# A change to a kernel

A Trainium2 kernel in raw Bass. Each change is traced through the code before it is run; then its result is given, and at the end why.

## The inputs

From the reference program:

~~~python
kernel_name = 'mk_rec_standalone_d1_rec_r8_047c03'
~~~

The reference program's inputs, by name, type and shape:

~~~text
r_dense: float32 [512, 13]
r_sparse: int32 [512, 26]
L0_rec_tables: float32 [26, 1250, 32]
L0_rec_lin_sparse_w: float32 [26, 1250]
L0_rec_lin_dense_w: float32 [13]
L0_rec_conv1_w: float32 [128, 676]
L0_rec_conv1_b: float32 [128]
L0_rec_conv2_w: float32 [128, 1664]
L0_rec_conv2_b: float32 [128]
L0_rec_cin_w: float32 [128, 1]
L0_rec_cin_b: float32 [1]
L0_rec_W1: float32 [845, 1024]
L0_rec_b1: float32 [1024]
L0_rec_W2: float32 [1024, 512]
L0_rec_b2: float32 [512]
L0_rec_W3: float32 [512, 256]
L0_rec_b3: float32 [256]
L0_rec_deep_w: float32 [256, 1]
L0_rec_deep_b: float32 [1]
L0_rec_bias: float32 [1]
~~~

## The kernel

This version passes the check below.

~~~python
from contextlib import ExitStack
import concourse.bass as bass
from concourse import mybir
F32 = mybir.dt.float32
F32R = mybir.dt.float32r
I32 = mybir.dt.int32
U32 = mybir.dt.uint32
ALU = mybir.AluOpType
ACT = mybir.ActivationFunctionType
AX = mybir.AxisListType
P = 128
B, M, V, E, ND = 512, 26, 1250, 32, 13
ROW = E + 1
HALF = 64
CH = 512
CB = CH // E
PB = 2 * CB
NPAIR = B // PB
GM = P // PB
NG = M // GM
ML = M - NG * GM
GJ = NG + 1
NPR = M * (M + 1) // 2
UT = 3
UK = NPR // UT
T2 = M * HALF // P
XLO = 32
XK = XLO + M
D1, D2, D3 = 1024, 512, 256
K1, K2, K3 = 7, D1 // P, D2 // P
K1_LAST = ML * E + ND
WP = 512
DENSE_AT = 96
RX = 3
GSEM = 4
RING = 3
RP = 3
COPIED = (2, 3, 6, 7, 10, 11)
SPREAD = tuple(t for t in range(T2) if t not in COPIED)
NC, NS = len(COPIED), len(SPREAD)
RC = 5
LAY_AT = 3
GROUPS = ((0, 1, 2, 3), (4, 5, 6, 7), (8, 9, 10, 11), (12,))
SUMS_IN = ({1: ((1, 0), (1, 1)), 2: ((1, 2),)},
           {0: ((1, 0), (1, 1)), 1: ((1, 2),), 3: ((2, 0),)},
           {0: ((1, 1), (1, 2)), 3: ((2, 0), (2, 1))},
           {0: ((1, 2),), 2: ((2, 0),), 3: ((2, 1),)})
L1_IN = ({2: 0, 3: 1}, {1: 0, 2: 1}, {1: 0, 2: 1}, {0: 0, 1: 1})
X_LOW_AT, TURN_AT, FOLD1_AT, PIECE_AT = (12, 11, 9, 5), (9, 9, 9, 9), (5, 5, 7, 7), 11
WARM = 60
C_B1, C_B2, C_B3, C_DEEP, C_CB1, C_CB2, C_CIN1, C_CIN2, C_AUX, C_END = 0, 8, 12, 14, 16, 17, 18, 20, 22, 23
SMALL_AT = 0
IND_AT = SMALL_AT + C_END
W1A_AT = IND_AT + PB
W1B_AT = W1A_AT + UT * P
FIX_AT = W1B_AT + UT * P
SEL1_AT = FIX_AT + UT * M
CONST = SEL1_AT + NPR
def build(nc, idx, table, dense_t, const, w2, mlp1, mlp2, mlp3, sel2, laid, out):
    with ExitStack() as ctx:
        top = [nc.sbuf_base]
        def space(n):
            at = (top[0] + 63) // 64 * 64
            top[0] = at + n
            assert top[0] <= nc.sbuf_usable_end, top[0]
            return at
        def sb(name, shape, dt=F32, at=None):
            n = 4
            for k in shape[1:]:
                n *= k
            return nc.alloc_sbuf_tensor_at(name, shape, dt, offset=space(n) if at is None else at)
        def ps(name, shape, dt=F32):
            return ctx.enter_context(nc.psum_tensor(name, shape, dt))
        def sem(name):
            return ctx.enter_context(nc.semaphore(name))
        const_sb = sb("const_sb", [P, CONST])
        small_sb = const_sb[:, SMALL_AT:IND_AT]
        ind_sb = const_sb[:, IND_AT:W1A_AT]
        w1a_sb = const_sb[0:UK, W1A_AT:W1B_AT].rearrange("p (u o) -> p u o", u=UT)
        w1b_sb = const_sb[0:UK, W1B_AT:FIX_AT].rearrange("p (u o) -> p u o", u=UT)
        fix_sb = const_sb[0:UK, FIX_AT:SEL1_AT].rearrange("p (u m) -> p u m", u=UT)
        sel1_f = const_sb[:, SEL1_AT:CONST].rearrange("p (u k) -> p u k", u=UT)
        aux = sb("aux", [P, B])
        lin = sb("lin", [P, NPAIR])
        lin16 = sb("lin16", [NPAIR, PB])
        lin_row = sb("lin_row", [1, B])
        row_sb = sb("row_sb", [1, B])
        fold = sb("fold", [P, 2, NPAIR, CB])
        m1_hi = sb("m1_hi", [P, K1, D1], F32R)
        m1_lo = sb("m1_lo", [P, K1, D1], F32R)
        wpiece = [sb(f"wpiece{k}", [P, WP]) for k in range(2)]
        res1 = [sb(f"res1_{k}", [P, CH]) for k in range(2)]
        res2 = [sb(f"res2_{k}", [P, CH]) for k in range(2)]
        at_a = space(2 * K1 * B * 4)
        sq = [sb(f"sq{k}", [P, UT, 2, CH], F32, at_a + k * UT * 2 * CH * 4) for k in range(2)]
        xt_hi = sb("xt_hi", [P, K1, B], F32R, at_a)
        xt_lo = sb("xt_lo", [P, K1, B], F32R, at_a + K1 * B * 4)
        at_c = space(0)
        xk = [sb(f"xk{k}", [P, 2, CH]) for k in range(2)]
        at_prod = space(0)
        prod = [sb(f"prod{k}", [P, 2, CH]) for k in range(RP)]
        copied = [sb(f"copied{k}", [P, 2, CH]) for k in range(RC)]
        raw = [sb(f"raw{k}", [P, CH]) for k in range(RX)]
        x = [sb(f"x{k}", [P, CH], F32R) for k in range(RX)]
        w1_sb = sb("w1_sb", [UK, UT, P])
        w2_sb = sb("w2_sb", [P, T2, HALF])
        sel1_sb = sb("sel1_sb", [P, UT, UK], F32R)
        sel2_sb = sb("sel2_sb", [P, T2, P], F32R)
        emb = sb("emb", [P, NPAIR, GJ, ROW])
        xt = sb("xt", [P, K1, B])
        idx_sb = sb("idx_sb", [P, 2, NPAIR, GJ], I32)
        wrap = sb("wrap", [P, NPAIR, GJ])
        inside = sb("inside", [P, NPAIR, GJ])
        clamped = sb("clamped", [P, NPAIR, GJ])
        rows = sb("rows", [P, NPAIR, GJ], U32)
        end_c = top[0]
        sel2_f = sb("sel2_f", [P, T2, P], F32, at_prod)
        top[0] = at_c
        m2_hi = sb("m2_hi", [P, K2, D2], F32R)
        m2_lo = sb("m2_lo", [P, K2, D2], F32R)
        m3_hi = sb("m3_hi", [P, K3, D3], F32R)
        m3_lo = sb("m3_lo", [P, K3, D3], F32R)
        h1_hi = sb("h1_hi", [P, K2, B], F32R)
        h1_lo = sb("h1_lo", [P, K2, B], F32R)
        hf = [sb(f"hf{k}", [P, B]) for k in range(2)]
        h3 = sb("h3", [P, 2, B])
        top[0] = max(top[0], end_c)
        h2_hi, h2_lo = xt_hi, xt_lo
        ring = [ps(f"ring{k}", [P, 2, CH]) for k in range(RING)]
        conv = [ps(f"conv{k}", [P, CH]) for k in range(2)]
        row_ps = conv[(NPAIR - 1) % 2]
        idx_in, const_in, w2_in = sem("idx_in"), sem("const_in"), sem("w2_in")
        sel_in, dense_in = sem("sel_in"), sem("dense_in")
        piece_in = [sem("piece_in0"), sem("piece_in1")]
        piece_hi, piece_lo = sem("piece_hi"), sem("piece_lo")
        idx_step, zeroed, raw_zero = sem("idx_step"), sem("zeroed"), sem("raw_zero")
        rows_in = [sem(f"rows_in{k}") for k in range(GSEM)]
        laid_in = [sem(f"laid_in{k}") for k in range(RX)]
        raw_in = [sem(f"raw_in{k}") for k in range(RX)]
        copy_in = [sem(f"copy_in{k}") for k in range(RC)]
        sel_done = sem("sel_done")
        w1_step, fix_done = sem("w1_step"), sem("fix_done")
        x_hi_done, x_lo_done = sem("x_hi_done"), sem("x_lo_done")
        sums_done, sq_done = sem("sums_done"), sem("sq_done")
        l1_done, l1_read, xk_ready = sem("l1_done"), sem("l1_read"), sem("xk_ready")
        spread_done, prod_done, main_done = sem("spread_done"), sem("prod_done"), sem("main_done")
        l2_read, fold1_done, fold2_done = sem("l2_read"), sem("fold1_done"), sem("fold2_done")
        turned, xt_hi_done, xt_lo_done = sem("turned"), sem("xt_hi_done"), sem("xt_lo_done")
        lin_step, lin_done, lin_copied, lin_in = sem("lin_step"), sem("lin_done"), sem("lin_copied"), sem("lin_in")
        mlp_done, tanh_done = sem("mlp_done"), sem("tanh_done")
        h_hi_done, h_lo_done = sem("h_hi_done"), sem("h_lo_done")
        row_done, row_read, out_done = sem("row_done"), sem("row_read"), sem("out_done")
        NTILE = NPAIR * T2
        KW = 2 * K1
        PIECES = KW + K2 + K3 // 2
        ROWS = 16 * GJ
        LAID, RAW = 32, 32
        MLP_BANKS = [conv[NPAIR % 2][:, :], ring[0][:, 0, :]]
        MT = [D1 // P, D2 // P, D3 // P]
        HT = sum(MT)
        def piece(k):
            if k < KW:
                n, at = P if k // 2 < K1 - 1 else K1_LAST, k % 2 * WP
                return (wpiece[k % 2][0:n, :], mlp1[k // 2 * P:k // 2 * P + n, at:at + WP],
                        m1_hi[0:n, k // 2, at:at + WP], m1_lo[0:n, k // 2, at:at + WP])
            if k < KW + K2:
                j = k - KW
                return (wpiece[k % 2][:, :], mlp2[j * P:(j + 1) * P, :], m2_hi[:, j, :], m2_lo[:, j, :])
            j = 2 * (k - KW - K2)
            return (wpiece[k % 2][:, :].rearrange("p (k n) -> p k n", k=2),
                    mlp3[j * P:(j + 2) * P, :].rearrange("(k p) n -> p k n", p=P),
                    m3_hi[:, j:j + 2, :], m3_lo[:, j:j + 2, :])
        slot_of, freed_by = {}, {}
        def sums_in(i, g):
            return [(i + ahead, u) for ahead, u in SUMS_IN[min(i, 3)].get(g, ()) if i + ahead < NPAIR]
        def spreads_in(i, g):
            if g + 1 < len(GROUPS):
                return [T2 * i + t for t in GROUPS[g + 1] if t in SPREAD]
            return [T2 * (i + 1) + t for t in GROUPS[0] if t in SPREAD and i + 1 < NPAIR]
        def spreads_up_to(r):
            return NS * (r // T2) + SPREAD.index(r % T2) + 1
        def copies_up_to(r):
            return NC * (r // T2) + COPIED.index(r % T2) + 1
        def tile_of_copy(n):
            return T2 * (n // NC) + COPIED[n % NC]
        def tile_of_spread(n):
            return T2 * (n // NS) + SPREAD[n % NS]
        def prod_of(r):
            if r % T2 in COPIED:
                return copied[(copies_up_to(r) - 1) % RC]
            return prod[(spreads_up_to(r) - 1) % RP]
        def enter(entry, order=[]):
            slot_of[entry] = len(order) % RING
            freed_by[entry] = order[-RING] if len(order) >= RING else None
            order.append(entry)
        for u in range(UT):
            enter(("sums", 0, u))
        for r in spreads_in(-1, len(GROUPS) - 1):
            enter(("spread", r))
        for i in range(NPAIR):
            for g in range(len(GROUPS)):
                for r in spreads_in(i, g):
                    enter(("spread", r))
                for j, u in sums_in(i, g):
                    enter(("sums", j, u))
        def l1_bank(i, c):
            return conv[1 if (i, c) == (0, 1) else i % 2]
        def sums_bank(i, u):
            return ring[slot_of["sums", i, u]]
        def spread_bank(r):
            return ring[slot_of["spread", r]]
        block = ctx.enter_context(nc.Block())
        @block.sync
        def _(sp):
            def load_piece(k):
                if k >= 2:
                    sp.wait_ge(piece_lo, k - 1)
                dst, src, _, _ = piece(k)
                sp.dma_start(dst, src).then_inc(piece_in[k % 2], 16)
            def lay_out(i):
                sp.wait_ge(rows_in[i % GSEM], ROWS * (i // GSEM + 1))
                sp.dma_start(laid[i, 0:NG * GM, :].rearrange("(j m) (b e) -> (m b) j e", m=GM, e=E),
                             emb[:, i, 0:NG, 0:E]).then_inc(laid_in[i % RX], 16)
                sp.dma_start(laid[i, NG * GM:M, :].rearrange("m (b e) -> (m b) e", e=E),
                             emb[0:ML * PB, i, NG, 0:E]).then_inc(laid_in[i % RX], 16)
            def fetch(i):
                sp.wait_ge(laid_in[i % RX], LAID * (i // RX + 1))
                if i < RX:
                    sp.wait_ge(raw_zero, i + 1)
                else:
                    sp.wait_ge(x_lo_done, 2 * (i - RX + 1))
                for c in range(2):
                    sp.dma_start(raw[i % RX][HALF * c:HALF * c + M, :], laid[i, :, c * CH:(c + 1) * CH])\
                      .then_inc(raw_in[i % RX], 16)
            def copy(n):
                r = tile_of_copy(n)
                i, t = r // T2, r % T2
                if n >= RC:
                    sp.wait_ge(main_done, tile_of_copy(n - RC) + 1)
                sp.wait_ge(laid_in[i % RX], LAID * (i // RX + 1))
                for k in range(2):
                    sp.dma_start(copied[n % RC][HALF * k:HALF * (k + 1), :, :].rearrange("p c n -> p (c n)"),
                                 laid[i, 2 * t + k, :].partition_broadcast(HALF)).then_inc(copy_in[n % RC], 16)
            sp.dma_start(idx_sb[:, :, :, :], idx).then_inc(idx_in, 16)
            sp.dma_start(const_sb[:, :], const).then_inc(const_in, 16)
            sp.dma_start(sel2_f[:, :, :], sel2).then_inc(sel_in, 16)
            sp.dma_start(w2_sb[:, :, :], w2).then_inc(w2_in, 16)
            lay_out(0)
            fetch(0)
            for n in range(RC):
                copy(n)
            lay_out(1)
            fetch(1)
            sp.wait_ge(zeroed, 1)
            sp.dma_start(aux[DENSE_AT:DENSE_AT + ND, :], dense_t).then_inc(dense_in, 16)
            sp.dma_start(xt[ML * E:K1_LAST, K1 - 1, :], dense_t).then_inc(dense_in, 16)
            for i in range(NPAIR):
                if i < KW:
                    load_piece(i)
                for k in range(NC):
                    n = NC * i + RC + k
                    if n < NC * NPAIR:
                        copy(n)
                    if i == 0 and k == 1:
                        lay_out(2)
                        fetch(2)
                    if k == (NC - 1 if i < 2 else LAY_AT) and i + RX < NPAIR:
                        lay_out(i + RX)
                if i + RX < NPAIR:
                    fetch(i + RX)
            for k in range(KW, PIECES):
                load_piece(k)
            sp.wait_ge(lin_copied, 1)
            sp.dma_start(lin_row[:, :], lin16[:, :]).then_inc(lin_in, 16)
            sp.wait_ge(row_read, 1)
            sp.dma_start(out.rearrange("(a b) -> a b", a=1), row_sb[:, :]).then_inc(out_done, 16)
            sp.wait_ge(out_done, 16)
        @block.gpsimd
        def _(pool):
            def gather(i):
                if i:
                    pool.wait_ge(laid_in[(i - 1) % RX], LAID * ((i - 1) // RX + 1))
                if i >= GSEM:
                    pool.wait_ge(rows_in[i % GSEM], ROWS * (i // GSEM))
                for j in range(GJ):
                    n = P if j < NG else ML * PB
                    pool.indirect_dma_start(
                        out=emb[0:n, i, j, :], out_offset=None, in_=table,
                        in_offset=bass.IndirectOffsetOnAxis(ap=rows[0:n, i, j:j + 1], axis=0),
                    ).then_inc(rows_in[i % GSEM], 16)
            def split_piece(k):
                src, _, hi, lo = piece(k)
                pool.wait_ge(piece_in[k % 2], 16 * (k // 2 + 1))
                nc.gpsimd.tensor_copy(hi, src).then_inc(piece_hi, 1)
                pool.wait_ge(piece_hi, k + 1)
                nc.gpsimd.tensor_tensor(lo, src, hi.bitcast(F32), ALU.subtract).then_inc(piece_lo, 1)
            for k in range(RX):
                nc.gpsimd.memset(raw[k][:, :], 0.0).then_inc(raw_zero, 1)
            pool.wait_ge(idx_step, 5)
            for i in range(NPAIR):
                gather(i)
            for k in range(K1):
                n = P if k < K1 - 1 else K1_LAST
                pool.wait_ge(xt_hi_done, k + 1)
                nc.gpsimd.tensor_tensor(xt_lo[0:n, k, :], xt[0:n, k, :], xt_hi[0:n, k, :].bitcast(F32),
                                        ALU.subtract).then_inc(xt_lo_done, 1)
            pool.wait_ge(main_done, NTILE)
            pool.wait_ge(lin_done, 1)
            for k in range(KW, PIECES):
                split_piece(k)
        @block.tensor
        def _(pe):
            def slot_free(*entry):
                last = freed_by[entry]
                if last is None:
                    return
                if last[0] == "spread":
                    pe.wait_ge(prod_done, last[1] + 1)
                else:
                    pe.wait_ge(sq_done, 2 * (UT * last[1] + last[2]) + 2)
            def sums_of(i, u):
                if u == 0:
                    pe.wait_ge(x_lo_done, 2 * (i + 1))
                slot_free("sums", i, u)
                for c in range(2):
                    at = HALF * c
                    mm = nc.tensor.matmul(sums_bank(i, u)[0:UK, c, :], sel1_sb[at:at + XK, u, :],
                                          x[i % RX][at:at + XK, :], start=True, stop=True)
                mm.then_inc(sums_done, 1)
            def layer1(i, c):
                if i and c == 0:
                    pe.wait_ge(l1_read, 2 * i)
                if i > 1 and c == 0:
                    pe.wait_ge(l2_read, i - 1)
                if i and c:
                    pe.wait_ge(l1_read, 2 * i + 1)
                for u in range(UT):
                    pe.wait_ge(sq_done, 2 * (UT * i + u) + c + 1)
                    mm = nc.tensor.matmul(l1_bank(i, c)[:, :], w1_sb[:, u, :], sq[i % 2][0:UK, u, c, :],
                                          start=(u == 0), stop=(u == UT - 1))
                mm.then_inc(l1_done, 1)
            def spread_tile(r):
                i, t = r // T2, r % T2
                if t == 0:
                    pe.wait_ge(x_lo_done, 2 * (i + 1))
                slot_free("spread", r)
                for c in range(2):
                    at = HALF * c
                    mm = nc.tensor.matmul(spread_bank(r)[:, c, :], sel2_sb[at:at + XK, t, :],
                                          x[i % RX][at:at + XK, :], start=True, stop=True)
                mm.then_inc(spread_done, 1)
            def main(r):
                i, t = r // T2, r % T2
                if t == 0:
                    pe.wait_ge(l1_read, 2 * (i + 1))
                pe.wait_ge(prod_done, r + 1)
                for c in range(2):
                    mm = nc.tensor.matmul(conv[i % 2][c * HALF:(c + 1) * HALF, :], w2_sb[:, t, :], prod_of(r)[:, c, :],
                                          start=(t == 0), stop=(t == T2 - 1))
                mm.then_inc(main_done, 1)
            pe.wait_ge(const_in, 16)
            pe.wait_ge(w1_step, 2)
            for u in range(UT):
                mm = nc.tensor.matmul(conv[0][0:M, 0:P], fix_sb[:, u, :], w1a_sb[:, u, :],
                                      start=(u == 0), stop=(u == UT - 1))
            mm.then_inc(fix_done, 1)
            pe.wait_ge(sel_done, 1)
            for k in range(WARM):
                nc.tensor.matmul(conv[1][0:UK, 0:2 * UK], sel1_sb[:, 0, :], sel1_sb[:, 0:2, :].rearrange("p u k -> p (u k)"),
                                 start=True, stop=True)
            for u in range(UT):
                sums_of(0, u)
            pe.wait_ge(sel_done, 2)
            spread_tile(0)
            spread_tile(1)
            pe.wait_ge(w1_step, 4)
            layer1(0, 0)
            layer1(0, 1)
            pe.wait_ge(w2_in, 16)
            for i in range(NPAIR):
                for g, tiles_now in enumerate(GROUPS):
                    for r in spreads_in(i, g):
                        spread_tile(r)
                    for j, u in sums_in(i, g):
                        sums_of(j, u)
                    for t in tiles_now:
                        main(T2 * i + t)
                    if g in L1_IN[min(i, 3)] and i + 1 < NPAIR:
                        layer1(i + 1, L1_IN[min(i, 3)][g])
            pe.wait_ge(lin_step, 1)
            nc.tensor.matmul(ring[1][0:NPAIR, 1, 0:PB], lin[:, :], ind_sb[:, :], start=True, stop=False)
            nc.tensor.matmul(ring[1][0:NPAIR, 1, 0:PB], emb[0:ML * PB, :, NG, E], ind_sb[0:ML * PB, :],
                             start=False, stop=True).then_inc(lin_done, 1)
            pe.wait_ge(xt_lo_done, K1)
            pe.wait_ge(l2_read, NPAIR - 1)
            n = 0
            for layer, (hi, lo, kt, xh, xl) in enumerate((
                    (m1_hi, m1_lo, K1, xt_hi, xt_lo), (m2_hi, m2_lo, K2, h1_hi, h1_lo),
                    (m3_hi, m3_lo, K3, h2_hi, h2_lo))):
                before = sum(MT[:layer])
                pe.wait_ge(piece_lo, (KW, KW + K2, PIECES)[layer])
                for mt in range(MT[layer]):
                    if n >= 2:
                        pe.wait_ge(tanh_done, n - 1)
                    for k in range(kt):
                        if layer and mt == 0:
                            pe.wait_ge(h_lo_done, before - kt + k + 1)
                        r = K1_LAST if layer == 0 and k == K1 - 1 else P
                        for j, (w, h) in enumerate(((hi, xh), (lo, xh), (hi, xl))):
                            mm = nc.tensor.matmul(MLP_BANKS[n % 2], w[0:r, k, mt * P:(mt + 1) * P],
                                                  h[0:r, k, :], start=(k == 0 and j == 0),
                                                  stop=(k == kt - 1 and j == 2))
                    mm.then_inc(mlp_done, 1)
                    n += 1
                if layer == 0:
                    pe.wait_ge(fold1_done, NPAIR)
                    pe.wait_ge(fold2_done, NPAIR)
                    pe.wait_ge(dense_in, 32)
                    pe.wait_ge(l2_read, NPAIR)
                    nc.tensor.matmul(row_ps[0:1, :], small_sb[:, C_AUX:C_AUX + 1], aux[:, :], start=True, stop=False)
                    by_c = row_ps[0:1, :].rearrange("p (i c b) -> p c i b", c=2, b=CB)
                    for k, col in enumerate((C_CIN1, C_CIN2)):
                        for c in range(2):
                            nc.tensor.matmul(by_c[:, c], small_sb[:, col + c:col + c + 1],
                                             fold[:, k, :, :], start=False, stop=False, skip_group_check=True)
            for k in range(D3 // P):
                pe.wait_ge(tanh_done, HT - D3 // P + k + 1)
                mm = nc.tensor.matmul(row_ps[0:1, :], small_sb[:, C_DEEP + k:C_DEEP + k + 1], h3[:, k, :],
                                      start=False, stop=(k == D3 // P - 1))
            mm.then_inc(row_done, 1)
        @block.scalar
        def _(act):
            def x_high(i):
                act.wait_ge(raw_in[i % RX], RAW * (i // RX + 1))
                if i < RX:
                    act.wait_ge(zeroed, 2 + i)
                else:
                    act.wait_ge(spread_done, NS * (i - RX + 1))
                nc.scalar.activation(x[i % RX][0:DENSE_AT, :], raw[i % RX][0:DENSE_AT, :], ACT.Copy)\
                  .then_inc(x_hi_done, 1)
            def squares(i, u):
                act.wait_ge(sums_done, UT * i + u + 1)
                if i >= 2 and u == 0:
                    act.wait_ge(l1_done, 2 * (i - 1))
                for c in range(2):
                    nc.scalar.activation(sq[i % 2][0:UK, u, c, :], sums_bank(i, u)[0:UK, c, :], ACT.Square)\
                      .then_inc(sq_done, 1)
            def sigmoid(i, c):
                bank = l1_bank(i, c)
                act.wait_ge(l1_done, 2 * i + c + 1)
                if c == 0 and i >= 2:
                    act.wait_ge(prod_done, T2 * (i - 1))
                    act.wait_ge(fold1_done, i - 1)
                for q in range(2):
                    nc.scalar.activation(xk[i % 2][q * HALF:(q + 1) * HALF, c, :], bank[0:HALF, :], ACT.Sigmoid,
                                         bias=small_sb[0:HALF, C_CB1:C_CB1 + 1]).then_inc(xk_ready, 1)
                nc.scalar.activation(res1[i % 2][c * HALF:(c + 1) * HALF, :], bank[HALF:P, :], ACT.Sigmoid,
                                     bias=small_sb[HALF:P, C_CB1:C_CB1 + 1]).then_inc(l1_read, 1)
            def sigmoid2(i):
                act.wait_ge(main_done, T2 * (i + 1))
                if i >= 2:
                    act.wait_ge(fold2_done, i - 1)
                nc.scalar.activation(res2[i % 2][:, :], conv[i % 2][:, :], ACT.Sigmoid,
                                     bias=small_sb[:, C_CB2:C_CB2 + 1]).then_inc(l2_read, 1)
            def piece_high(k):
                src, _, hi, _ = piece(k)
                act.wait_ge(piece_in[k % 2], 16 * (k // 2 + 1))
                nc.scalar.activation(hi, src, ACT.Copy).then_inc(piece_hi, 1)
            act.wait_ge(zeroed, 1)
            nc.scalar.activation(row_sb[0:1, 0:1], aux[0:1, 0:1], ACT.Sigmoid)
            act.wait_ge(const_in, 16)
            nc.scalar.activation(sel1_sb[:, :, :], sel1_f[:, :, :], ACT.Copy).then_inc(sel_done, 1)
            act.wait_ge(sel_in, 16)
            nc.scalar.activation(sel2_sb[:, :, :], sel2_f[:, :, :], ACT.Copy).then_inc(sel_done, 1)
            x_high(0)
            for u in range(UT):
                squares(0, u)
            act.wait_ge(sel_done, 2)
            sigmoid(0, 0)
            sigmoid(0, 1)
            x_high(1)
            for u in range(UT):
                squares(1, u)
            sigmoid(1, 0)
            x_high(2)
            sigmoid(1, 1)
            for i in range(1, NPAIR):
                sigmoid2(i - 1)
                if i + 1 < NPAIR:
                    for u in range((0, 1)[i - 1] if i < 3 else 2, UT):
                        squares(i + 1, u)
                if i == 1:
                    sigmoid(2, 0)
                if i + 2 < NPAIR:
                    x_high(i + 2)
                if i <= KW:
                    piece_high(i - 1)
                if i + 1 < NPAIR:
                    for c in range(1 if i == 1 else 0, 2):
                        sigmoid(i + 1, c)
                if i + 2 < NPAIR:
                    for u in range(1 if i == 1 else 2):
                        squares(i + 2, u)
            act.wait_ge(l1_done, 2 * NPAIR)
            act.wait_ge(turned, 2 * NPAIR)
            act.wait_ge(dense_in, 32)
            for k in range(K1):
                n = P if k < K1 - 1 else K1_LAST
                nc.scalar.activation(xt_hi[0:n, k, :], xt[0:n, k, :], ACT.Copy).then_inc(xt_hi_done, 1)
            sigmoid2(NPAIR - 1)
            act.wait_ge(lin_done, 1)
            nc.scalar.activation(lin16[:, :], ring[1][0:NPAIR, 1, 0:PB], ACT.Copy).then_inc(lin_copied, 1)
            n = 0
            for layer, bias in enumerate((C_B1, C_B2, C_B3)):
                for mt in range(MT[layer]):
                    act.wait_ge(mlp_done, n + 1)
                    if layer < 2 and n >= 2:
                        act.wait_ge(h_lo_done, n - 1)
                    dst = hf[n % 2][:, :] if layer < 2 else h3[:, mt, :]
                    nc.scalar.activation(dst, MLP_BANKS[n % 2], ACT.Tanh,
                                         bias=small_sb[:, bias + mt:bias + mt + 1]).then_inc(tanh_done, 1)
                    n += 1
        @block.vector
        def _(dve):
            def x_low(i):
                dve.wait_ge(x_hi_done, i + 1)
                for c in range(2):
                    at = HALF * c
                    nc.vector.tensor_tensor(x[i % RX][at + XLO:at + XK, :], raw[i % RX][at:at + M, :],
                                            x[i % RX][at:at + M, :].bitcast(F32), ALU.subtract).then_inc(x_lo_done, 1)
            def fold1_of(i):
                dve.wait_ge(l1_read, 2 * (i + 1))
                nc.vector.tensor_reduce(fold[:, 0, i, :], res1[i % 2][:, :].rearrange("p (b d) -> p b d", d=E),
                                        AX.X, ALU.add).then_inc(fold1_done, 1)
            def fold2_of(i):
                dve.wait_ge(l2_read, i + 1)
                nc.vector.tensor_reduce(fold[:, 1, i, :], res2[i % 2][:, :].rearrange("p (b d) -> p b d", d=E),
                                        AX.X, ALU.add).then_inc(fold2_done, 1)
            def piece_low(k):
                src, _, hi, lo = piece(k)
                dve.wait_ge(piece_hi, k + 1)
                nc.vector.tensor_tensor(lo, src, hi.bitcast(F32), ALU.subtract).then_inc(piece_lo, 1)
            def turn(i):
                dve.wait_ge(rows_in[i % GSEM], ROWS * (i // GSEM + 1))
                at = i * PB
                nc.vector.transpose(xt[:, 0:NG, at:at + PB], emb[:, i, 0:NG, 0:E]).then_inc(turned, 1)
                nc.vector.transpose(xt[0:ML * E, K1 - 1, at:at + PB], emb[0:ML * PB, i, NG, 0:E]).then_inc(turned, 1)
            dve.wait_ge(idx_in, 16)
            nc.vector.tensor_scalar(wrap[:, :, :], idx_sb[:, 0, :, :], 0.0, float(V), ALU.is_lt, ALU.mult)\
              .then_inc(idx_step, 1)
            dve.wait_ge(idx_step, 1)
            nc.vector.tensor_tensor(inside[:, :, :], idx_sb[:, 0, :, :], wrap[:, :, :], ALU.add).then_inc(idx_step, 1)
            dve.wait_ge(idx_step, 2)
            nc.vector.tensor_scalar(clamped[:, :, :], inside[:, :, :], 0.0, float(V - 1), ALU.max, ALU.min)\
              .then_inc(idx_step, 1)
            dve.wait_ge(idx_step, 3)
            nc.vector.tensor_tensor(rows[:, :, :], clamped[:, :, :], idx_sb[:, 1, :, :], ALU.add).then_inc(idx_step, 2)
            nc.vector.memset(aux[:, :], 1.0).then_inc(zeroed, 1)
            for k in range(RX):
                nc.vector.memset(x[k][:, :].bitcast(F32), 0.0).then_inc(zeroed, 1)
            dve.wait_ge(const_in, 16)
            nc.vector.tensor_tensor(w1b_sb[:, :, :], w1a_sb[:, :, :], w1b_sb[:, :, :], ALU.add).then_inc(w1_step, 1)
            dve.wait_ge(w1_step, 1)
            nc.vector.tensor_scalar(w1a_sb[:, :, :], w1b_sb[:, :, :], 0.5, None, ALU.mult).then_inc(w1_step, 1)
            dve.wait_ge(fix_done, 1)
            nc.vector.tensor_copy(w1a_sb[0:M, 0, :], conv[0][0:M, 0:P]).then_inc(w1_step, 1)
            dve.wait_ge(w1_step, 3)
            nc.vector.tensor_copy(w1_sb[:, :, :], w1a_sb[:, :, :]).then_inc(w1_step, 1)
            x_low(0)
            for i in range(NPAIR):
                for t in range(T2):
                    r = i * T2 + t
                    n = copies_up_to(r) - 1 if t in COPIED else spreads_up_to(r) - 1
                    if t == 0:
                        dve.wait_ge(xk_ready, 4 * (i + 1))
                    if t in COPIED:
                        dve.wait_ge(copy_in[n % RC], 32 * (n // RC + 1))
                        left = copied[n % RC]
                    else:
                        dve.wait_ge(spread_done, n + 1)
                        if n >= RP:
                            dve.wait_ge(main_done, tile_of_spread(n - RP) + 1)
                        left = spread_bank(r)
                    nc.vector.tensor_tensor(prod_of(r)[:, :, :].rearrange("p c n -> p (c n)"),
                                            left[:, :, :].rearrange("p c n -> p (c n)"),
                                            xk[i % 2][:, :, :].rearrange("p c n -> p (c n)"),
                                            ALU.mult).then_inc(prod_done, 1)
                    k = min(i, 3)
                    if i == 0 and t == 3:
                        x_low(1)
                    if t == X_LOW_AT[k] and i + 2 < NPAIR:
                        x_low(i + 2)
                    if t == FOLD1_AT[k]:
                        fold1_of(i)
                    if t == (0 if i == NPAIR - 1 else TURN_AT[k]):
                        turn(i)
                    if t == TURN_AT[k] and i:
                        fold2_of(i - 1)
                    if t == PIECE_AT and 1 <= i <= KW:
                        piece_low(i - 1)
            nc.vector.tensor_reduce(lin[:, :], emb[:, :, 0:NG, E], AX.X, ALU.add).then_inc(lin_step, 1)
            fold2_of(NPAIR - 1)
            dve.wait_ge(lin_step, 1)
            dve.wait_ge(lin_done, 1)
            n = 0
            for layer, (hi, lo) in enumerate(((h1_hi, h1_lo), (h2_hi, h2_lo))):
                for mt in range(MT[layer]):
                    dve.wait_ge(tanh_done, n + 1)
                    if layer and mt == 0:
                        dve.wait_ge(mlp_done, MT[0])
                    nc.vector.tensor_copy(hi[:, mt, :], hf[n % 2][:, :]).then_inc(h_hi_done, 1)
                    dve.wait_ge(h_hi_done, n + 1)
                    nc.vector.tensor_tensor(lo[:, mt, :], hf[n % 2][:, :], hi[:, mt, :].bitcast(F32),
                                            ALU.subtract).then_inc(h_lo_done, 1)
                    n += 1
            dve.wait_ge(row_done, 1)
            dve.wait_ge(lin_in, 16)
            nc.vector.tensor_tensor(row_sb[:, :], row_ps[0:1, :], lin_row[:, :], ALU.add).then_inc(row_read, 1)
def kernel(r_dense, r_sparse, L0_rec_tables, L0_rec_lin_sparse_w, L0_rec_lin_dense_w, L0_rec_conv1_w,
           L0_rec_conv1_b, L0_rec_conv2_w, L0_rec_conv2_b, L0_rec_cin_w, L0_rec_cin_b, L0_rec_W1, L0_rec_b1,
           L0_rec_W2, L0_rec_b2, L0_rec_W3, L0_rec_b3, L0_rec_deep_w, L0_rec_deep_b, L0_rec_bias):
    import numpy as np
    import concourse.bacc as bacc
    from concourse.bass_utils import run_bass_kernel_spmd
    a = np.asarray
    f32 = np.float32
    first = np.array([m for m in range(M)] + [m for m in range(M) for n in range(m + 1, M)])
    second = np.array([m for m in range(M)] + [n for m in range(M) for n in range(m + 1, M)])
    tiles = lambda w: np.ascontiguousarray(w.reshape(UT, UK, -1).transpose(1, 0, 2))
    conv1 = a(L0_rec_conv1_w).reshape(P, M, M)
    conv2 = a(L0_rec_conv2_w)[HALF:].reshape(HALF, HALF, T2, 2)
    pair_of = np.arange(NPR)
    sel1 = np.zeros((P, NPR), f32)
    sel2 = np.zeros((P, T2, 2, HALF), f32)
    for at in (0, XLO, HALF, HALF + XLO):
        sel1[at + first, pair_of] = 1
        sel1[at + second, pair_of] = 1
        for m in range(M):
            sel2[at + m, m // 2, m % 2, :] = 1
    fix = np.zeros((NPR, M), f32)
    fix[pair_of, first] = -1
    fix[pair_of, second] = -1
    fix[np.arange(M), np.arange(M)] = 1
    p = np.arange(P)
    feature = np.zeros((P, GJ), np.int32)
    for j in range(GJ):
        n = P if j < NG else ML * PB
        feature[:n, j] = j * GM + p[:n] // PB
    batch = np.broadcast_to(p[:, None] % PB, feature.shape)
    at = np.arange(NPAIR)[None, :, None] * PB + batch[:, None, :]
    idx = a(r_sparse)[at, np.broadcast_to(feature[:, None, :], at.shape)]
    ind = np.zeros((P, PB), f32)
    ind[p, p % PB] = 1
    small = np.zeros((P, C_END), f32)
    small[:, C_B1:C_B2] = a(L0_rec_b1).reshape(-1, P).T
    small[:, C_B2:C_B3] = a(L0_rec_b2).reshape(-1, P).T
    small[:, C_B3:C_DEEP] = a(L0_rec_b3).reshape(-1, P).T
    small[:, C_DEEP:C_CB1] = a(L0_rec_deep_w).reshape(-1, P).T
    small[:, C_CB1] = a(L0_rec_conv1_b)
    for j in range(2):
        small[j * HALF:(j + 1) * HALF, C_CB2] = a(L0_rec_conv2_b)[HALF:]
        small[j * HALF:(j + 1) * HALF, C_CIN1 + j] = a(L0_rec_cin_w)[:HALF, 0]
        small[j * HALF:(j + 1) * HALF, C_CIN2 + j] = a(L0_rec_cin_w)[HALF:, 0]
    small[0, C_AUX], small[1, C_AUX], small[2, C_AUX] = a(L0_rec_cin_b)[0], a(L0_rec_deep_b)[0], a(L0_rec_bias)[0]
    small[DENSE_AT:DENSE_AT + ND, C_AUX] = a(L0_rec_lin_dense_w)
    mlp1 = np.zeros((K1 * P, D1), f32)
    mlp1[:M * E + ND] = a(L0_rec_W1)
    base = np.broadcast_to(feature[:, None, :] * V, idx.shape)
    rowwise = lambda w: tiles(w).reshape(UK, -1)
    const = np.zeros((P, CONST), f32)
    const[:, SMALL_AT:IND_AT] = small
    const[:, IND_AT:W1A_AT] = ind
    const[:UK, W1A_AT:W1B_AT] = rowwise(conv1[:, first, second].T)
    const[:UK, W1B_AT:FIX_AT] = rowwise(conv1[:, second, first].T)
    const[:UK, FIX_AT:SEL1_AT] = rowwise(fix)
    const[:, SEL1_AT:CONST] = sel1
    arrays = {
        "idx": np.ascontiguousarray(np.stack([idx, base], axis=1).astype(np.int32)),
        "table": np.concatenate([a(L0_rec_tables), a(L0_rec_lin_sparse_w)[:, :, None]], axis=2).reshape(M * V, ROW),
        "dense_t": np.ascontiguousarray(a(r_dense).T),
        "const": const,
        "w2": np.ascontiguousarray(conv2.transpose(3, 1, 2, 0).reshape(P, T2, HALF)),
        "mlp1": mlp1, "mlp2": a(L0_rec_W2), "mlp3": a(L0_rec_W3),
        "sel2": np.ascontiguousarray(sel2.reshape(P, T2, P)),
    }
    nc = bacc.Bacc("TRN2", target_bir_lowering=False, num_devices=1)
    args = {k: nc.dram_tensor(f"in_{k}", v.shape, mybir.dt.from_np(v.dtype), kind="ExternalInput").ap()
            for k, v in arrays.items()}
    laid = nc.dram_tensor("laid", (NPAIR, M, 2 * CH), F32, kind="Internal").ap()
    out = nc.dram_tensor("out_row", (B,), F32, kind="ExternalOutput").ap()
    build(nc, laid=laid, out=out, **args)
    r = run_bass_kernel_spmd(nc, [{f"in_{k}": v for k, v in arrays.items()}], core_ids=[0])
    return r.results[0]["out_row"]
~~~

## The check

Each version is built for the chip and then run in the instruction-level simulator with its race detector on. The run must end, and the outputs must be finite and agree with the reference within bounds. A version can fail by a data race, a semaphore race, a deadlock, NaN or inf, wrong values, a read of memory that it has not written, or a refusal by the build. The simulator fills memory that was never written with NaN and refuses most reads of bytes that still belong to an earlier tile.

## Change 1, to the kernel above

~~~diff
--- before.py
+++ after.py
@@ -46,7 +46,7 @@
            {0: ((1, 1), (1, 2)), 3: ((2, 0), (2, 1))},
            {0: ((1, 2),), 2: ((2, 0),), 3: ((2, 1),)})
 L1_IN = ({2: 0, 3: 1}, {1: 0, 2: 1}, {1: 0, 2: 1}, {0: 0, 1: 1})
-X_LOW_AT, TURN_AT, FOLD1_AT, PIECE_AT = (12, 11, 9, 5), (9, 9, 9, 9), (5, 5, 7, 7), 11
+X_LOW_AT, TURN_AT, FOLD1_AT, PIECE_AT = 12, (9, 9, 9, 9), (5, 5, 7, 7), 11
 WARM = 60
 C_B1, C_B2, C_B3, C_DEEP, C_CB1, C_CB2, C_CIN1, C_CIN2, C_AUX, C_END = 0, 8, 12, 14, 16, 17, 18, 20, 22, 23
 SMALL_AT = 0
@@ -288,6 +288,13 @@
                         out=emb[0:n, i, j, :], out_offset=None, in_=table,
                         in_offset=bass.IndirectOffsetOnAxis(ap=rows[0:n, i, j:j + 1], axis=0),
                     ).then_inc(rows_in[i % GSEM], 16)
+            def x_low(i):
+                pool.wait_ge(x_hi_done, i + 1)
+                pool.wait_ge(x_lo_done, 2 * i)
+                for c in range(2):
+                    at = HALF * c
+                    nc.gpsimd.tensor_tensor(x[i % RX][at + XLO:at + XK, :], raw[i % RX][at:at + M, :],
+                                            x[i % RX][at:at + M, :].bitcast(F32), ALU.subtract).then_inc(x_lo_done, 1)
             def split_piece(k):
                 src, _, hi, lo = piece(k)
                 pool.wait_ge(piece_in[k % 2], 16 * (k // 2 + 1))
@@ -297,8 +304,13 @@
             for k in range(RX):
                 nc.gpsimd.memset(raw[k][:, :], 0.0).then_inc(raw_zero, 1)
             pool.wait_ge(idx_step, 5)
+            for i in range(RX):
+                gather(i)
             for i in range(NPAIR):
-                gather(i)
+                if i and i + 2 < NPAIR:
+                    x_low(i + 2)
+                if i + RX < NPAIR:
+                    gather(i + RX)
             for k in range(K1):
                 n = P if k < K1 - 1 else K1_LAST
                 pool.wait_ge(xt_hi_done, k + 1)
@@ -588,8 +600,8 @@
                     k = min(i, 3)
                     if i == 0 and t == 3:
                         x_low(1)
-                    if t == X_LOW_AT[k] and i + 2 < NPAIR:
-                        x_low(i + 2)
+                    if i == 0 and t == X_LOW_AT:
+                        x_low(2)
                     if t == FOLD1_AT[k]:
                         fold1_of(i)
                     if t == (0 if i == NPAIR - 1 else TURN_AT[k]):
~~~

### Trace

1. The diff, hunk by hunk.
- Hunk 1: `X_LOW_AT` becomes the scalar 12.
- Hunk 2: a GpSimd copy of `x_low(i)`. It writes `x[i % RX]` partitions `at + 32 : at + 58` as F32R, reads `raw[i % RX]` and `x[i % RX]` partitions `at : at + 26`, waits on `x_hi_done`, `x_lo_done`, and increments `x_lo_done`.
- Hunk 3: the pool order becomes gather 0, 1, 2, 3, then x_low(3), gather(4), x_low(4), gather(5) and so on. It touches `rows_in`, `laid_in`, `emb`.
- Hunk 4: VectorE keeps x_low(0), x_low(1), x_low(2) only.

2. Constants. CB = 16, PB = 32, NPAIR = 16, GM = 4, NG = 6, ML = 2, GJ = 7, T2 = 13, NS = 7, NC = 6, XK = 58, KW = 14. Every x_low still occurs once: VectorE 0, 1, 2 (the third at i = 0, t = 12, as the old `X_LOW_AT[0]`), pool i = 1..13 gives 3..15. Gathers: 0..2, then `gather(i + RX)` for i = 0..12 gives 3..15.

3. Legality. All three operands are SBUF. The passing code already builds `nc.gpsimd.tensor_tensor(xt_lo...)` with an F32R output, so the dtype is settled by the build. New on this engine is the shift: inputs start at partition 0 or 64, output at 32 or 96. The Trainium skill, page "GPSIMD Engine Reference", states that core k owns partitions 16k..16k+15 for ordinary compute, and lists a wider addressing reach for cores 0 and 1. Both inputs share a start partition. Whether the builder refuses a shifted output on GpSimd, the Trainium skill does not say; this stays a residual risk.

4. Semaphore `x_lo_done` now has two incrementers. Can a wait be met by the wrong one? Pool x_low(3) has `pool.wait_ge(x_lo_done, 2 * i)` = 6, which only VectorE's six increments can reach. Later calls wait for 2i, so pool increments 7, 8 follow 1..6, and 9, 10 follow 7, 8. The waiters use even values only: `2 * (i + 1)` on PE, `2 * (i - RX + 1)` in `fetch`. The `2 * i` wait closes this.

5. Buffer `x[i % 3]`, write after read. Readers of pair i−3 on PE are `sums_of` and `spread_tile`. `x_high(i)` waits `spread_done >= NS * (i - RX + 1)`; the sums of pair i−3 are issued on PE before its last spread, and the Trainium skill, page "TensorE: Matmul & The Clock Gate", states that matmuls start and end in program order. Pool x_low(i) waits `x_hi_done >= i + 1`, so it inherits that order and the read of the high half. Partitions 32..57 were written by `x_high` over `0:DENSE_AT`, ordered by the same wait; 96..121 by `memset` and by x_low(i−3), which the `2 * i` wait covers.

6. Buffer `raw[i % 3]`. x_low reads after `x_high` waited `raw_in`. `fetch(i + 3)` overwrites after `x_lo_done >= 2 * (i + 1)`, which implies x_high(i) too. Ordered. Pool neighbours are gathers into `emb`, reading `rows`, disjoint from `x` and `raw`.

7. New dependency: gather(j) now sits behind x_low(j−1) for j ≥ 4, hence behind x_high(j−1), fetch(j−1), `spread_done >= 7(j−3)`. SP's order: iteration i issues load_piece(i), copies 6i+5..6i+10, lay_out(i+3) after k = 5 (i < 2) or k = 3, fetch(i+3) last. lay_out(i+3) waits on gather(i+3), behind x_low(i+2), behind fetch(i+2), issued in iteration i−1. SP alone forms no cycle; ACT's position of `x_high` decides.

8. First case, x_low(3). ACT reaches x_high(3) in i = 1 after sigmoid2(0), squares(2, 0..2), sigmoid(2, 0). These need main_done 13, `x_lo_done >= 6`, and `l1_done >= 5`, that is layer1(2, 0), issued in PE i = 1 after group 1, so mains 13..20 come first. Pair 1's copied tiles t = 2, 3, 6, 7 are copies 6..9, all in SP iteration 0 (5..10). fetch(3) ends iteration 0 and needs gather(3), which precedes x_low(3). PE i = 1, groups 0 and 1 need sums of pair 2 only; group 3 needs `sums_of(3, 0)` with `x_lo_done >= 8`. VectorE pair 1 up to t = 7 needs xk_ready 8, fold1_of(1) at t = 5 with l1_read 4: available. x_low(3) runs, then gather(4). SP iteration 1 issues copy 11 (tile 24) first, copies 12..16 need main_done of copies 7..11 in pair 1, groups 0 to 2, which precede group 3's wait.

9. x_high(4), ACT i = 2. Before it: piece_high(0), sigmoid(2, 1), squares(3, 0), sigmoid2(1), squares(3, 1..2). Sums (3, 1), (3, 2) sit in PE i = 2, group 0, ahead of its mains. x_high(4) needs `spread_done >= 14` and fetch(4) at the end of SP iteration 1, which needs `x_lo_done >= 4`. No pair-2 main is required. x_low(4) and gather(5) follow.

10. Steady trip, i = 5. SP: load_piece(5) needs `piece_lo >= 4` (VectorE pair 4, t = 11); copies 35..38; lay_out(8) needs gather(8), behind x_low(7), behind x_high(7) in ACT i = 5. That needs sigmoid2(4) (main_done 65, copies up to 29), squares(6, 2) (PE i = 5, group 0, after spreads 4, 5 whose ring slots belong to pair 4's tail, pair 5's first tiles or sums of pair 6), `spread_done >= 35`, fetch(7) from iteration 4. Pair 5's copies 30..35 are all issued before lay_out(8). gather(8) waits `laid_in` of pair 7, issued in iteration 4. PE i = 5, group 2 waits `x_lo_done >= 16`, met by x_low(7). The chain is free of cycles.

11. `turn(i)` on VectorE waits `rows_in[i % 4] >= 112 * (i // 4 + 1)` during pair i. Could gather(i+4)'s increments blur it? The threshold is first reached by gather(i) alone, since gather(i+4) waits for that same value before issuing. gather(i+4) is now behind x_low(i+3), later than before. `lay_out(i)` is likewise safe.

12. Last trips. i = 12: x_low(14), gather(15); i = 13: x_low(15), needing x_high(15) at ACT i = 13 and fetch(15) in SP iteration 12. The pool then waits `xt_hi_done`, which needs `turned >= 32`; turn(15) needs gather(15), already issued.

13. Removed VectorE waits: `x_hi_done >= i + 1` for 3..15. Did later VectorE work lean on them? Products wait xk_ready, copy_in, spread_done, main_done; `piece_low` waits piece_hi; the `lin` reduce over `emb` follows turn(0..15), each waiting its gather. `prod_of(r)` for copied tiles is rewritten only after SP's main_done wait. None needs `x_hi_done`.

14. Weighing. No certain fault is found. The riskiest new access is the GpSimd write into `x[i % RX]` with its increments on a shared semaphore, closed by `pool.wait_ge(x_hi_done, i + 1)` and `pool.wait_ge(x_lo_done, 2 * i)`. The remaining risk is a refusal of the partition-shifted GpSimd operand. The forecast is a pass.

Verdict before the run: it passes the check (chance of passing: 72 in 100).

### Result

The version failed with a data race.

~~~text
RaceCondition: Serialization hazard (Pool instruction with Q7 core 0 reading SBUF partitions 64-79 then Pool instruction with Q7 core 4 reading SBUF partitions 64-79): the earlier instruction is Pool instruction #38 and engine Pool is only synchronized with Pool instructions through #7 when the current instruction issues; two Q7 cores both reading, or both writing, the same 16 SBUF partitions at the same time can corrupt data and hang the Pool engine (seen on trn2 hardware). Make the Pool engine wait for the earlier instruction's completion before it issues the current one.
Earlier instruction:
I-753 :  PL TensorTensor out=[dt.float32r@x0_81_set+49152:[[512, 26], [1, 512]]] in=[dt.float32@raw0_78_set+32768:[[512, 26], [1, 512]], dt.float32@x0_81_set+32768:[[512, 26], [1, 512]]] op=AluOpType.subtract  update:S[x_lo_done]++1
Current instruction:
I-758 :  PL DMACopy out=[dt.float32@emb_88_set+924:[[3696, 128], [1, 33]]] in=[dt.float32@in_table_set:[[33, 32500], [1, 33]], dt.uint32@rows_94_set+28:[[112, 128], [1, 1]], R[Pool_last_index_756]] queue=qPoolDynamic mode=Copy oob_is_err=True cce_op=AluOpType.bypass single_packet=False ant_dge_precooked=False  update:S[rows_in0]+=16
~~~

## Trying a fix

The earlier instruction is `x_low(3)`, c = 1, on Pool: output offset 49152 = 96·512, input offset 32768 = 64·512. Q7 cores are counted from the operand's start, so core 0 reads partitions 64-79. The current one is `gather(4)`, j = 0 (`rows` offset 28 = 4·7, `emb` offset 924 = 28·33); its index operand starts at 0, so core 4 reads 64-79. Hunk 3 places this gather directly behind `x_low(3)`. Its `laid_in` wait covers pair 3's layout, not the subtract, and program order does not join the cores. Every later `x_low` and gather pair has the same gap. The repair must make Pool wait for both subtracts. A wait for `2 * (i + 1)` at the end of Pool's `x_low` covers all thirteen calls, and the work after the last one.

~~~diff
--- before.py
+++ after.py
@@ -296,4 +296,5 @@
                     nc.gpsimd.tensor_tensor(x[i % RX][at + XLO:at + XK, :], raw[i % RX][at:at + M, :],
                                             x[i % RX][at:at + M, :].bitcast(F32), ALU.subtract).then_inc(x_lo_done, 1)
+                pool.wait_ge(x_lo_done, 2 * (i + 1))
             def split_piece(k):
                 src, _, hi, lo = piece(k)
~~~

After `x_low(3)` the count reaches 8 only when both its subtracts complete, so `gather(4)` issues with the cores joined. The wait needs only work already issued, so it adds no deadlock cycle. In the other direction, `x_hi_done` implies `raw_in`, `laid_in` and the completed gather of that pair. The two subtracts of one call read and write disjoint partitions. The remaining risk is a hidden race or another core hazard later; a pass is likely. Chance of passing: 85 in 100.

The patched version passed the check.

The run confirms that the added wait ends the reported hazard and hid no second fault that the check finds; the patched version was not run on a chip. It cures the fault and gives up the overlap of Pool's subtracts with the next gather. "Wait for both subtracts" overstates the need: the inputs of the `c = 0` half start at 0, like the gather's index operand, so only the `c = 1` half clashes with the gather. The `c = 0` output starts at 32, but the gather's rows are written into `emb` by the DMA engines. After `x_low(15)` the wait is spare, since `xt_hi_done` already implies it through `l1_done`.

## Why change 1 failed

The deciding rule comes from the message: two cores must not both read, or both write, the same 16 partitions at once, even in different tensors. The Trainium skill, page "GPSIMD Engine Reference", adds that consecutive Pool instructions are no barrier between cores. In the passing kernel the gathers followed memsets that start at partition 0, so each partition stayed with one core. A run on a chip could fail too: the message says that this overlap can corrupt data and hang the Pool engine, as seen on trn2.

The trace in hindsight. Step 6 went wrong: "Pool neighbours are gathers into `emb`, reading `rows`, disjoint from `x` and `raw`." The tensors are disjoint, but the step took that to close the question and never compared partitions per core. Steps 10 and 11 looked at the gather's waits on `laid_in` and `rows_in` for deadlock and for the counts, not for whether they follow the `x_low` just before it. Step 3 saw the start at 64 but applied the map 16k..16k+15, which is the case of start 0, and tested only for refusal; the build accepted the shifted output. Step 14 then ranked the wrong access. The counts of steps 2 and 4 hold, and the patched version showed no second fault.

To carry over. When a compute instruction with an operand that starts at a nonzero partition is put on GpSimd, map its Q7 cores from each operand's own start partition. Compare them with every Pool instruction before or after it that may still be running at the same time, indirect DMAs included. Where different cores both read or both write the same 16 partitions, even of different tensors, look for a wait on the earlier instruction's completion.
